# Normalized int4 gated feed-forward layers around an S4 convolution, with residuals

A Trainium2 kernel in Tile, and a series of changes to it. Each change is traced through the code, then its result is given.

The kernel takes 2048 tokens in four blocks of 512 and runs eight jobs from `JOBS`; each job is one gated feed-forward of one block, with `gate_up` (64 steps) and then `down`. Packed int4 weights are unpacked on the Vector engine and stored to the DRAM tiles `w_q` and `wd_q`, for wave 0 before `fast()` and for the rest by hooks of job 0, and `load_w` and `load_down` read them back three steps ahead. Activations are transposed on the Tensor engine by `turn` into a high and a low float32r part of tag `xT`, which has two slots, while partial sums live in PSUM tag `acc` and are rescaled between groups. Hooks stored by step number interleave normalization, weight unpacking, S4 tables and block loads with the matmuls. Data dependencies and slot releases are tracked automatically in the order in which the code writes the instructions, and `in_written_order` additionally fixes the written order on Activation (start only) and on DVE.

## The inputs

The reference program's inputs, by name, type and shape:

~~~text
L0_attn_u: float32 [2, 1024, 1024]
L0_attn_Lambda_ri: float32 [64, 2]
L0_attn_p_ri: float32 [64, 2]
L0_attn_q_ri: float32 [64, 2]
L0_attn_Vc_ri: float32 [64, 64, 2]
L0_attn_Ct_ri: float32 [1, 64, 2]
L0_attn_Bp: float32 [64, 1]
L0_attn_D: float32 [1]
L0_attn_log_step: float32 [1]
L0_ffn_gate_qweight: int32 [128, 2752]
L0_ffn_gate_scales: float32 [8, 2752]
L0_ffn_gate_qzeros: int32 [8, 344]
L0_ffn_gate_g_idx: int32 [1024]
L0_ffn_up_qweight: int32 [128, 2752]
L0_ffn_up_scales: float32 [8, 2752]
L0_ffn_up_qzeros: int32 [8, 344]
L0_ffn_up_g_idx: int32 [1024]
L0_ffn_down_qweight: int32 [344, 1024]
L0_ffn_down_scales: float32 [21, 1024]
L0_ffn_down_qzeros: int32 [21, 128]
L0_ffn_down_g_idx: int32 [2752]
~~~

## The kernel

This version passes the check below. Parts that the changes do not touch are left out, as marked.

~~~python
import math
from contextlib import ExitStack
import concourse.bass as bass
import concourse.tile as tile
from concourse import mybir
from concourse.masks import make_identity
from concourse._compat import with_exitstack
F32 = mybir.dt.float32
BF16 = mybir.dt.bfloat16
I32 = mybir.dt.int32
U8 = mybir.dt.uint8
F32R = mybir.dt.float32r
AF = mybir.ActivationFunctionType
ALU = mybir.AluOpType
AX = mybir.AxisListType
PSUM = bass.MemoryType.PSUM
DRAM = bass.MemoryType.DRAM
P = 128
HID = 1024
INTER = 2752
TOK = 2048
TB = 512
NT = TB // P
NC = HID // P
NF = (INTER + P - 1) // P
GK = 8
GD = 21
TW = 6
WIDE = INTER // P
HALF = INTER - WIDE * P
WAVES = [list(range(3 * w, 3 * w + 3)) for w in range(5)] + [[15, 16], [17, 18], [19, 20]]
STEPS = [(w, g) for w in range(len(WAVES)) for g in range(GK)]
NH = HID // 512
NST = 64
EPS = 1e-5
# ... lines 36 to 38 left out
ROUND = 12582912.0
def width(f):
    return min(P, INTER - f * P)
# ... lines 42 to 69 left out
    c_eight,
    c_shift,
    c_row,
    out,
):
    nc = tc.nc
    def in_written_order(*engines):
        last = {}
        for ins in list(nc.cur_bb.bb.instructions):
            if ins.engine in engines:
                if ins.engine in last:
                    tc.add_manual_dep(
                        ins,
                        last[ins.engine],
                        mybir.DependencyInfo(
                            mybir.DependencyClass.NoSync, mybir.DependencyReason.DATA
                        ),
                        reason="written order",
                    )
                last[ins.engine] = ins.name
    u = u.flatten_outer_dims()
    out = out.flatten_outer_dims()
    const = ctx.enter_context(tc.tile_pool(name="const", bufs=1))
    small = ctx.enter_context(tc.tile_pool(name="small", bufs=2))
    xpool = ctx.enter_context(tc.tile_pool(name="x", bufs=10))
    xtpool = ctx.enter_context(tc.tile_pool(name="xT", bufs=2))
    hpool = ctx.enter_context(tc.tile_pool(name="h", bufs=2 * NF))
    wpool = ctx.enter_context(tc.tile_pool(name="w", bufs=6))
    gpool = ctx.enter_context(tc.tile_pool(name="g", bufs=2))
    ypool = ctx.enter_context(tc.tile_pool(name="y", bufs=4))
    apool = ctx.enter_context(tc.tile_pool(name="acc", bufs=6, space=PSUM))
    ppool = ctx.enter_context(tc.tile_pool(name="ps", bufs=2, space=PSUM))
    dpool = ctx.enter_context(tc.tile_pool(name="dram", bufs=1, space=DRAM))
    def bank(name):
        return ppool.tile([P, 512], F32, tag="ps", name=name)
    def acc(name):
        return apool.tile([P, 512], F32, tag="acc", name=name)
    def t4(name):
        return xpool.tile([P, HID], F32, tag="x", name=name)
    def t2(name, dt=F32):
        return hpool.tile([P, 512], dt, tag="h", name=name)
    ident = const.tile([P, P], F32, tag="ident", name="ident")
    make_identity(nc, ident)
    row_t = const.tile([P, 1], F32, tag="row", name="row_t")
    shift_t = const.tile([P, 1], I32, tag="shift", name="shift_t")
    x = {}
    ln = {}
    def load_x(b, src):
        x[b] = []
        for t in range(NT):
            xt = t4(f"x_{b}_{t}")
            nc.sync.dma_start(xt, src[t])
            x[b].append(xt)
    def rows_of(dram, b):
        return [dram[bass.ds(b * TB + t * P, P), :] for t in range(NT)]
    def moments(b, k, then=None):
        name = f"{b}_{k}"
        stats = small.tile([P, NT, 2, 6], F32, tag="stats", name=f"stats_{name}")
        mv = small.tile([P, NT, 2], F32, tag="mv", name=f"mv_{name}")
        for t in range(NT):
            for i in range(2):
                nc.vector.bn_stats(stats[:, t, i, :], x[b][t][:, bass.ts(i, 512)])
            nc.vector.bn_aggr(mv[:, t, :], stats[:, t, :, :].rearrange("p a s -> p (a s)"))
            if then:
                then(t, mv[:, t, 0:1])
        ve = small.tile([P, NT], F32, tag="ve", name=f"ve_{name}")
        nc.vector.tensor_scalar(ve, mv[:, :, 1], EPS, None, ALU.add)
        r = small.tile([P, NT], F32, tag="r", name=f"r_{name}")
        half = small.tile([P, NT], I32, tag="half", name=f"half_{name}")
        nc.vector.tensor_scalar(half, ve.bitcast(I32), 1, None, ALU.logical_shift_right)
        nc.vector.tensor_scalar(
            r.bitcast(I32), half, -1.0, float(0x5F3759DF), ALU.mult, ALU.add
        )
        ln[b] = (mv, ve, r)
    def deviations(b, k, sign=1.0):
        mv, ve, r = ln.pop(b)
        e = small.tile([P, NT], F32, tag="e", name=f"e_{b}_{k}")
        for three in (3.0, 12.0, 768.0):
            nc.vector.tensor_tensor(e, r, r, ALU.mult)
            nc.vector.tensor_tensor(e, e, ve, ALU.mult)
            nc.vector.scalar_tensor_tensor(r, e, three, r, ALU.subtract, ALU.mult)
        nc.vector.tensor_scalar(r, r, -sign / 8192, None, ALU.mult)
        for t in range(NT):
            ln[b, t] = (mv[:, t, 0:1], r[:, t : t + 1], k)
    def normalized(b, t):
        m, r, k = ln[b, t]
        n = t4(f"xn_{b}_{k}_{t}")
        nc.vector.tensor_scalar(n, x[b][t], m, r, ALU.subtract, ALU.mult)
        return n
    def turned(n, half, name, bank=bank):
        ps = bank(name)
        for k in range(4):
            nc.tensor.transpose(ps[:, bass.ts(k, P)], n[:, bass.ts(4 * half + k, P)], ident)
        return ps.rearrange("p (c t) -> p c t", c=4)
    pieces = {}
    def turn(b, t, n, half, bank=bank):
        k = ln[b, t][2]
        if b not in pieces:
            pieces[b] = [
                xtpool.tile([P, NC, TB], F32R, tag="xT", name=f"xT{w}_{b}_{k}") for w in ("h", "l")
            ]
        hi, lo = (a[:, 4 * half : 4 * half + 4, bass.ts(t, P)] for a in pieces[b])
        ps = turned(n, half, f"pt_{b}_{k}_{t}_{half}", bank)
        nc.scalar.copy(hi, ps)
        nc.vector.tensor_tensor(lo, ps, hi.bitcast(F32), ALU.subtract)
    UNITS = 2 * WIDE + 1
    rat = const.tile([P, UNITS, GK], F32, tag="rat", name="rat")
    ratd = const.tile([P, NC, GD], F32, tag="ratd", name="ratd")
    s_gu = const.tile([P, UNITS, GK], F32, tag="s_gu", name="s_gu")
    s_dn = const.tile([P, NC, GD], F32, tag="s_dn", name="s_dn")
    z_dram = dpool.tile([2 * GK, INTER], BF16, tag="z", name="z_dram")
    zd_dram = dpool.tile([GD, HID], BF16, tag="zd", name="zd_dram")
    ok = const.tile([P, 8], F32, tag="ok", name="ok")
    flag = const.tile([1, 1], I32, tag="flag", name="flag")
    SEG = 8
    SEGD = 4
    def zero_points():
        n, nd = INTER // 8 // SEG, HID // 8 // SEGD
        z = t2("zq").bitcast(I32)[:, : n + nd]
        nc.gpsimd.memset(z, 0)
        for i, src in enumerate((gate_qz, up_qz)):
            own = slice(GK * SEG * i, GK * SEG * (i + 1))
            nc.scalar.dma_start(z[own, :n], src.rearrange("g (s n) -> (g s) n", s=SEG))
        nc.scalar.dma_start(z[: GD * SEGD, n:], down_qz.rearrange("g (s n) -> (g s) n", s=SEGD))
        zi = t4("zi").bitcast(I32)[:, : 8 * (n + nd)]
        for k in range(8):
            nc.vector.tensor_scalar(
# ... lines 197 to 202 left out
            )
        tab = t2("ztab").bitcast(BF16)[:, : 8 * (n + nd)]
        nc.vector.tensor_scalar(tab, zi, 1.0, None, ALU.add)
        nc.scalar.dma_start(z_dram.rearrange("g (s n) -> (g s) n", s=SEG), tab[:, : 8 * n])
        nc.scalar.dma_start(
            zd_dram.rearrange("g (s n) -> (g s) n", s=SEGD), tab[: GD * SEGD, 8 * n :]
        )
    def inverse(inv, s, name):
        sq = t2(f"sq_{name}")[:, : s.shape[1]]
        nc.vector.tensor_tensor(sq, s, s, ALU.mult)
        nc.vector.scalar_tensor_tensor(inv, sq, 2.0**-60, s, ALU.is_lt, ALU.add)
        nc.vector.reciprocal(inv, inv)
    def scale_rows(k0, k1, queue=nc.sync):
        n = k1 - k0
        row = t4(f"srow_{k0}") if n > 4 else t2(f"srow_{k0}")
        for m, src in enumerate((gate_s, up_s)):
            queue.dma_start(row[m * GK : (m + 1) * GK, : n * P], src[:, k0 * P : k1 * P])
        return row
    def scales(k0, k1, row):
        n = k1 - k0
        ps = bank(f"ps_s{k0}")
        u0, u1 = 2 * k0, 2 * k1
        for k in range(n):
            nc.tensor.transpose(
                ps[:, bass.ts(k, 2 * GK)], row[: 2 * GK, bass.ts(k, P)], ident[: 2 * GK, : 2 * GK]
            )
        if k1 == WIDE:
            row = t2("srow_half")
            for m, src in enumerate((gate_s, up_s)):
                nc.sync.dma_start(row[:GK, m * HALF : (m + 1) * HALF], src[:, WIDE * P :])
            nc.tensor.transpose(ps[:, bass.ts(2 * n, GK)], row[:GK, :P], ident[:GK, :GK])
            u1 = UNITS
        s = s_gu[:, u0:u1]
        flat = lambda a: a.rearrange("p u g -> p (u g)")
        nc.vector.tensor_copy(flat(s), ps[:, : (u1 - u0) * GK])
        inv = t2(f"inv_{k0}")[:, : (u1 - u0) * GK]
        inverse(inv, flat(s), k0)
        own = rat[:, u0:u1]
        inv = inv.rearrange("p (u g) -> p u g", g=GK)
        nc.vector.tensor_tensor(own[:, :, : GK - 1], s[:, :, : GK - 1], inv[:, :, 1:], ALU.mult)
        nc.vector.tensor_copy(own[:, :, GK - 1 :], s[:, :, GK - 1 :])
    def scales_down():
        ps = bank("ps_d")
        for i in range(2):
            row = t2(f"drow_{i}")
            nc.sync.dma_start(row[:GD], down_s[:, bass.ts(i, 512)])
            for k in range(4):
                nc.tensor.transpose(
                    ps[:, bass.ts(4 * i + k, GD)], row[:GD, bass.ts(k, P)], ident[:GD, :GD]
                )
        n = NC * GD
# ... lines 254 to 262 left out
    def in_range(s, col):
        n = s.shape[1]
        sq = t2(f"rs_{col}")[:, :n]
        nc.vector.tensor_tensor(sq, s, s, ALU.mult)
        for k, (op, lim) in enumerate(((ALU.is_ge, 2.0**-60), (ALU.is_le, 2.0**60))):
            t = t2(f"rg_{col}_{k}")[:, :n]
            nc.vector.tensor_scalar(t, sq, lim, None, op)
            nc.vector.tensor_reduce(ok[:, col + k : col + k + 1], t, AX.X, ALU.min)
    def in_order():
# ... lines 272 to 288 left out
        want = small.tile([32, 1], F32, tag="want", name="want")
# ... lines 290 to 295 left out
        all_ok = small.tile([P, 1], F32, tag="all_ok", name="all_ok")
        nc.vector.tensor_reduce(all_ok, ok[:, 0:6], AX.X, ALU.min)
        ps = bank("ps_ok")
        nc.tensor.matmul(ps[:1, :1], all_ok, ok[:, 6:7], start=True, stop=True)
        nc.vector.tensor_scalar(flag, ps[:1, :1], P - 0.5, None, ALU.is_lt)
    def units(w):
        got = [2 * f + i for i in range(2) for f in WAVES[w]]
        return got + [2 * WIDE] * (w == len(WAVES) - 1)
    width_of = lambda w: len(units(w)) * P
    w_q = [
        dpool.tile([HID, width_of(w)], F32, tag=f"wq{w}", name=f"wq{w}") for w in range(len(WAVES))
    ]
    wd_q = [dpool.tile([INTER, 512], F32, tag=f"wdq{a}", name=f"wdq{a}") for a in range(NH)]
    def columns(w):
        f0, f1 = WAVES[w][0], WAVES[w][-1] + 1
        got = [(i, f0 * P, f1 * P) for i in range(2)]
        if w == len(WAVES) - 1:
            got += [(i, WIDE * P, INTER) for i in range(2)]
        o = 0
        for i, lo, hi in got:
            yield slice(o, o + hi - lo), i, lo, hi
            o += hi - lo
    first_tile = wpool.tile([P, width_of(0)], F32R, tag="w", name="w_0_0")
    packed = {}
    NIBBLES = 0x0F0F0F0F
    def fetch(w):
        raw = t4(f"raw_{w}").bitcast(I32)[:, : width_of(w)]
        for own, i, lo, hi in columns(w):
            nc.sync.dma_start(raw[:, own], (gate_qw, up_qw)[i][:, lo:hi])
        packed[w] = [raw, None]
    def fetch_zeros(w):
        z = t2(f"z_{w}").bitcast(BF16)[:, : width_of(w)]
        for own, i, lo, hi in columns(w):
            src = z_dram[GK * i : GK * i + GK, lo:hi]
            nc.sync.dma_start(z[:, own], src.unsqueeze(1).to_broadcast([GK, 16, hi - lo]))
        packed[w][1] = z
    def bytes_of(raw, even):
        nc.vector.tensor_scalar(even, raw, NIBBLES, None, ALU.bitwise_and)
        nc.vector.tensor_scalar(raw, raw, 4, NIBBLES, ALU.logical_shift_right, ALU.bitwise_and)
        view = lambda a: a.bitcast(U8).rearrange("p (n k) -> p k n", k=4)
        return view(even), view(raw)
    def split(w):
        raw = packed[w][0]
        even = t4(f"even_{w}").bitcast(I32)[:, : width_of(w)]
        packed[w][0] = bytes_of(raw, even)
    def dequantize(w, j):
        parts, z = packed[w]
        q = wpool.tile([P, width_of(w)], F32R, tag="w", name=f"q_{w}_{j}")
        src = parts[j % 2][:, j // 2, :]
        nc.vector.tensor_tensor(q, src, z, ALU.subtract)
        dst = w_q[w].rearrange("(r j) n -> j r n", j=8)[j]
        if w == 0:
            nc.scalar.dma_start(first_tile[j:P:8].bitcast(F32), q[: P // 8].bitcast(F32))
        nc.sync.dma_start(dst, q.bitcast(F32))
        if j == 7:
            packed.pop(w)
    def fetch_down(a, rt):
        n = min(P, INTER // 8 - rt * P)
        cs = bass.ts(a, 512)
        both = t4(f"rawd_{a}_{rt}").bitcast(I32)[:n].rearrange("p (i n) -> p i n", i=2)
        nc.sync.dma_start(both[:, 0], down_qw[rt * P : rt * P + n, cs])
        z = t4(f"zd_{a}_{rt}").bitcast(BF16)[:n, :512]
        g0 = 8 * rt
        full = min(8, GD - g0)
        src = zd_dram[g0 : g0 + full, cs]
        nc.sync.dma_start(z[: 16 * full], src.unsqueeze(1).to_broadcast([full, 16, 512]))
        if n > 16 * full:
            rest = n - 16 * full
            nc.sync.dma_start(z[16 * full :], zd_dram[GD - 1 : GD, cs].to_broadcast([rest, 512]))
        packed[a, rt] = (both, z)
    def split_down(a, rt):
        both, z = packed[a, rt]
        packed[a, rt] = (bytes_of(both[:, 0], both[:, 1]), z)
    def dequantize_down(a, rt, j):
        parts, z = packed[a, rt]
        n = z.shape[0]
        q = wpool.tile([P, 512], F32R, tag="w", name=f"qd_{a}_{rt}_{j}")[:n]
        nc.vector.tensor_tensor(q, parts[j % 2][:, j // 2, :], z, ALU.subtract)
        rows = wd_q[a][8 * P * rt : 8 * P * rt + 8 * n]
        nc.sync.dma_start(rows.rearrange("(r j) n -> j r n", j=8)[j], q.bitcast(F32))
        if j == 7:
            packed.pop((a, rt))
    def first_weights(up, dn, at):
        for w in range(1, len(WAVES)):
            s0 = 8 * w - 12
            at(up, max(0, s0 - 3), lambda w=w: (fetch(w), fetch_zeros(w)))
            at(up, max(0, s0 - 1), lambda w=w: split(w))
            for j in range(8):
                s = s0 + j if w > 1 else (1, 2, 2, 3, 3, 3, 4, 4)[j]
                at(up, s, lambda w=w, j=j: dequantize(w, j))
        s0 = len(STEPS) - 12
        when = lambda n: (up, s0 + n) if n < 12 else (dn, (5 * (n - 12)) // 6)
        for n in range(6 * 8):
            k, j = divmod(n, 8)
            a, rt = divmod(k, 3)
            if j == 0:
                at(*when(max(0, n - 3)), lambda a=a, rt=rt: fetch_down(a, rt))
                at(*when(max(0, n - 1)), lambda a=a, rt=rt: split_down(a, rt))
            at(*when(n), lambda a=a, rt=rt, j=j: dequantize_down(a, rt, j))
    AHEAD = 3
    def load_w(j, s):
        if j == s == 0:
            return first_tile
        w, g = STEPS[s]
        t = wpool.tile([P, width_of(w)], F32R, tag="w", name=f"w_{j}_{s}")
        nc.sync.dma_start(t.bitcast(F32), w_q[w][bass.ts(g, P), :])
        return t
    def load_down(j, a, f):
        t = wpool.tile([P, 512], F32R, tag="w", name=f"wd_{j}_{a}_{f}")
        m = width(f)
        for o in range(0, P, m):
            nc.sync.dma_start(t[o : o + m].bitcast(F32), wd_q[a][f * P : f * P + m, :])
        return t
    h = {}
    def scaled(on_act, dst, src, sc):
        if on_act:
            nc.scalar.activation(dst, src, AF.Copy, scale=sc)
        else:
            nc.vector.tensor_tensor(dst, src, sc.to_broadcast([P, TB]), ALU.mult)
    def gate_up(j, b, hooks):
        hi, lo = pieces[b]
        ps = {}
        ready = {s: load_w(j, s) for s in range(AHEAD)}
        for s, (wi, g) in enumerate(STEPS):
            if s + AHEAD < len(STEPS):
                ready[s + AHEAD] = load_w(j, s + AHEAD)
            for hook in hooks.get(s, ()):
                hook()
            w = ready.pop(s)
            fs = WAVES[wi]
            n = len(fs)
            order = [(2 * f + i, i * n + u) for u, f in enumerate(fs) for i in range(2)]
            if wi == len(WAVES) - 1:
                order.append((2 * WIDE, 2 * n))
            for pos, (unit, col) in enumerate(order):
                if g == 0:
                    ps[unit] = acc(f"pg_{j}_{unit}")
                p = ps[unit]
                for k, part in enumerate((lo, hi)):
                    nc.tensor.matmul(
                        p,
                        w[:, bass.ts(col, P)],
                        part[:, g, :],
                        start=(g == 0 and k == 0),
                        stop=(g == GK - 1 and k == 1),
                        skip_group_check=True,
                    )
                if g < GK - 1:
                    on_act = unit % 2 == 0 or (j == 0 and pos == 1 and g % 4 < 3)
                    if unit == 2 * WIDE:
                        on_act = g % 2 == 0
                    scaled(on_act, p, p, rat[:, unit, g : g + 1])
                elif unit == 2 * WIDE:
                    gated_half(j, ps.pop(unit))
                elif unit % 2:
                    gated(j, unit // 2, ps.pop(unit - 1), ps.pop(unit))
        pieces.pop(b)
    def gated(j, f, pg, pu):
        g = gpool.tile([P, TB], F32, tag="g", name=f"g_{j}_{f}")
        nc.scalar.activation(g, pg, AF.Silu, scale=rat[:, 2 * f, GK - 1 :])
        hf = gpool.tile([P, TB], F32, tag="hf", name=f"hf_{j}_{f}")
        last = rat[:, 2 * f + 1, GK - 1 :]
        nc.vector.scalar_tensor_tensor(hf, pu, last, g, ALU.mult, ALU.mult)
        hi = hpool.tile([P, TB], F32R, tag="h", name=f"hh_{j}_{f}")
        nc.gpsimd.tensor_copy(hi, hf)
        lo = hpool.tile([P, TB], F32R, tag="h", name=f"hl_{j}_{f}")
        nc.gpsimd.tensor_tensor(lo, hf, hi.bitcast(F32), ALU.subtract)
        h[f] = (hi, lo)
    def gated_half(j, p):
        last = rat[:, 2 * WIDE, GK - 1 :]
        low, high = slice(0, HALF), slice(HALF, P)
        g = gpool.tile([P, TB], F32, tag="g", name=f"g_{j}_half")
        nc.scalar.activation(g[high], p[low], AF.Silu, scale=last[low])
        hf = gpool.tile([P, TB], F32, tag="hf", name=f"hf_{j}_half")
        nc.vector.scalar_tensor_tensor(hf[high], p[high], last[high], g[high], ALU.mult, ALU.mult)
        both = hpool.tile([P, TB], F32R, tag="h", name=f"hb_{j}")
        nc.vector.tensor_copy(both[high], hf[high])
        nc.vector.tensor_tensor(both[low], hf[high], both[high].bitcast(F32), ALU.subtract)
        h[WIDE] = (both,)
    yT = {}
    def down(j, b, hooks):
        steps = [(a, f) for a in range(NH) for f in range(NF)]
        ready = {d: load_down(j, *steps[d]) for d in range(AHEAD)}
        for d, (a, f) in enumerate(steps):
# ... lines 480 to 486 left out
            for c in range(4):
# ... lines 488 to 499 left out
                elif f == NF - 1:
                    y = ypool.tile([P, TB], F32, tag="y", name=f"y_{j}_{a}_{c}")
# ... lines 502 to 504 left out
    def back(b, a, t):
        ps = bank(f"pb_{b}_{a}_{t}")
        for c in range(4):
            nc.tensor.transpose(ps[:, bass.ts(c, P)], yT[a, c][:, bass.ts(t, P)], ident)
        part = x[b][t][:, bass.ts(a, 512)]
        nc.vector.tensor_tensor(part, part, ps, ALU.add)
    toeplitz = const.tile([P, HID], F32, tag="toeplitz", name="toeplitz")
    k_dram = dpool.tile([1, P - 1 + HID], F32, tag="k", name="k_dram")
    s4 = {}
    def s4_poles():
# ... lines 515 to 517 left out
        def tiny(n=1, dt=F32):
            used[0] += n
            return free[:, used[0] - n : used[0]].bitcast(dt)
# ... lines 521 to 529 left out
        nc.sync.dma_start(ls, log_step.partition_broadcast(P))
        rows = [t4("s4_sin"), t4("s4_cos")]
        for i in range(2):
            nc.sync.dma_start(rows[i], c_rows[i].partition_broadcast(P))
        sn, cs = rows
        yield
        y, n, r, e = tiny(), tiny(), tiny(), tiny()
        nc.vector.tensor_scalar(y, ls, -1.0, None, ALU.mult)
        nc.vector.tensor_scalar(n, y, LOG2E, ROUND, ALU.mult, ALU.add)
        nc.vector.tensor_scalar(n, n, -ROUND, None, ALU.add)
        nc.vector.scalar_tensor_tensor(r, n, -LN2_HI, y, ALU.mult, ALU.add)
        nc.vector.scalar_tensor_tensor(r, n, -LN2_LO, r, ALU.mult, ALU.add)
        nc.vector.tensor_scalar(e, r, 1.0 / math.factorial(8), 1.0 / math.factorial(7), ALU.mult, ALU.add)
        yield
        for k in range(6, -1, -1):
            nc.vector.tensor_scalar(e, e, r, 1.0 / math.factorial(k), ALU.mult, ALU.add)
        nc.vector.tensor_scalar(n, n, 128.0, 0.0, ALU.add, ALU.max)
        pw = tiny(1, I32)
        nc.vector.tensor_scalar(pw, n, 255.0, float(1 << 23), ALU.min, ALU.mult)
        alpha = tiny()
        nc.vector.tensor_tensor(alpha, e, pw.bitcast(F32), ALU.mult)
        yield
        neg = tiny(2)
        nc.vector.tensor_scalar(neg, vec[:, 0, :], -1.0, None, ALU.mult)
        dr = t4("s4_dr")
        nc.scalar.activation(dr, cs, AF.Copy, scale=neg[:, 0:1])
        di = sn
        nc.scalar.activation(di, sn, AF.Copy, scale=alpha)
        yield
        nc.vector.scalar_tensor_tensor(di, cs, neg[:, 1:2], di, ALU.mult, ALU.add)
        yield
        den = cs
        nc.vector.tensor_tensor(den, dr, dr, ALU.mult)
        yield
        sq = t4("s4_sq")
        nc.vector.tensor_tensor(sq, di, di, ALU.mult)
        yield
        nc.vector.tensor_tensor(den, den, sq, ALU.add)
        for c in range(NC):
            yield
            nc.vector.reciprocal(den[:, bass.ts(c, P)], den[:, bass.ts(c, P)])
        poles = sq
        yield
        nc.vector.tensor_tensor(poles[0:NST], dr[0:NST], den[0:NST], ALU.mult)
        yield
        nc.vector.tensor_tensor(poles[NST:P], di[NST:P], den[NST:P], ALU.mult)
        s4["poles"] = poles
        yield
        prod = vc[:, 2:4, :].rearrange("p c m -> p (c m)")[:, : 2 * NST].rearrange(
            "p (c m) -> p c m", c=2
        )
        nc.vector.tensor_tensor(
            prod,
            vcr.rearrange("p (m c) -> p c m", c=2),
# ... lines 584 to 587 left out
        nc.vector.tensor_reduce(bv, prod, AX.X, ALU.add)
        v = tiny(8).rearrange("p (k c) -> p k c", c=2)
        for j, val in enumerate((bv, vec[:, 1, :])):
            swap = tiny(2)
            nc.vector.tensor_copy(swap[:, 0:1], val[:, 1:2])
            nc.vector.tensor_scalar(swap[:, 1:2], val[:, 0:1], -1.0, None, ALU.mult)
            yield
            for i, src in enumerate((3, 2)):
                o = v[:, 2 * i + j, :]
                nc.vector.tensor_scalar(o, val, vec[:, src, 0:1], None, ALU.mult)
                nc.vector.scalar_tensor_tensor(o, swap, vec[:, src, 1:2], o, ALU.mult, ALU.add)
        wv = tiny(8).rearrange("p (k c) -> p k c", c=2)
        nc.vector.tensor_copy(wv[0:NST], v[0:NST])
        nc.vector.tensor_copy(wv[NST:P, :, 0], v[NST:P, :, 1])
        nc.vector.tensor_scalar(wv[NST:P, :, 1], v[NST:P, :, 0], -1.0, None, ALU.mult)
        s4["weights"] = wv.rearrange("p k c -> p (k c)")
    def s4_roots():
        ps = bank("s4_sums")
        for c in range(NC):
            nc.tensor.matmul(
                ps[:, 8 * c : 8 * c + 8],
                s4["poles"][:, bass.ts(c, P)],
                s4["weights"],
                start=True,
# ... lines 612 to 615 left out
        def tiny(n):
            used[0] += n
            return work[:, used[0] - n : used[0]]
        sums = tiny(8 * NC).rearrange("p (c k) -> p c k", k=8)
        nc.vector.tensor_copy(sums.rearrange("p c k -> p (c k)"), ps[:, : 8 * NC])
        half = tiny(2 * NC).rearrange("p (i c) -> p i c", i=2)
        nc.sync.dma_start(half, c_half)
        eight = tiny(2 * 64).rearrange("p (i r c) -> p i r c", i=2, c=NC)
        for i in range(2):
            src = c_eight[i].rearrange("(r v c) -> r v c", r=8, v=8)[:, 0, :]
# ... lines 626 to 629 left out
        def op(o, l, r, f):
            if o not in tmp:
                tmp[o] = tiny(NC)
            nc.vector.tensor_tensor(tmp[o], l, r, f)
            return tmp[o]
        mul, add, sub = ALU.mult, ALU.add, ALU.subtract
        yield
        pr = op("pr", op("m0", a["01r"], a["10r"], mul), op("m1", a["01i"], a["10i"], mul), sub)
        pi = op("pi", op("m0", a["01r"], a["10i"], mul), op("m1", a["01i"], a["10r"], mul), add)
        dr = op("dr", hc, a["11r"], mul)
        nc.vector.tensor_scalar(dr, dr, 1.0, None, add)
        di = op("di", hc, a["11i"], mul)
        sc = op("sc", op("m0", dr, dr, mul), op("m1", di, di, mul), add)
        nc.vector.reciprocal(sc, sc)
        yield
        sc = op("sc", sc, hc, mul)
        nr = op("nr", op("m0", pr, dr, mul), op("m1", pi, di, mul), add)
        ni = op("ni", op("m0", pi, dr, mul), op("m1", pr, di, mul), sub)
        rr = op("qr", a["00r"], op("nr", nr, sc, mul), sub)
        ri = op("qi", a["00i"], op("ni", ni, sc, mul), sub)
        yield
        fr = op("fr", op("m0", hc, rr, mul), op("m1", hs, ri, mul), sub)
        fi = op("fi", op("m0", hc, ri, mul), op("m1", hs, rr, mul), add)
        ec, es = eight[:, 0], eight[:, 1]
        wide = lambda v: v.unsqueeze(1).to_broadcast([P, 8, NC])
        m0, m1 = (tiny(64).rearrange("p (r c) -> p r c", c=NC) for _ in range(2))
        se = tiny(16).rearrange("p (i r) -> p i r", i=2)
        for i, (x0, x1, f) in enumerate(((fr, fi, sub), (fi, fr, add))):
            yield
            nc.vector.tensor_tensor(m0, ec, wide(x0), mul)
            nc.vector.tensor_tensor(m1, es, wide(x1), mul)
            nc.vector.tensor_tensor(m0, m0, m1, f)
            nc.vector.tensor_reduce(se[:, i, :], m0, AX.X, add)
        nc.vector.tensor_scalar(se[:, 1, :], se[:, 1, :], -1.0, None, mul)
        s4["se"] = se
    def s4_response():
# ... lines 666 to 710 left out
    def s4_tables():
        yield from s4_poles()
        yield
        yield from s4_roots()
        yield
        s4_response()
        yield
        s4_toeplitz()
# ... lines 719 to 734 left out
    def turn_whole(n, name):
        s = t4(name).rearrange("p (c t) -> p c t", c=NC)
        for half in range(2):
            ps = turned(n, half, f"{name}_{half}")
            dst = s[:, 4 * half : 4 * half + 4, :]
            if half:
                nc.vector.tensor_copy(dst, ps)
            else:
                nc.scalar.copy(dst, ps)
        return s
    def general():
        w_f = [
            dpool.tile([P, 2, NC, width(f)], F32, tag=f"wf{f}", name=f"wf{f}") for f in range(NF)
        ]
        wd_f = [dpool.tile([width(f), HID], F32, tag=f"wdf{f}", name=f"wdf{f}") for f in range(NF)]
        def one_hot(dst, idx_dram, n, groups, packed, name):
            raw = t4(f"ix_{name}")
            i = raw[:, :n].bitcast(I32)
# ... lines 753 to 763 left out
        def gather_table(dst, s_dram, z_dram, groups, n, name):
# ... lines 765 to 768 left out
            z = small.tile([P, P], I32, tag="z", name=f"z_{name}")[96:P, : n // 8]
# ... lines 770 to 783 left out
        def table(s_dram, z_dram, groups, n, name):
            tab = t2(f"tab_{name}").bitcast(BF16)
            gather_table(tab[:, :n], s_dram, z_dram, groups, n, name)
            return tab
# ... lines 788 to 868 left out
        def packed_rows(n, t, xt, name):
            for half in range(2):
                ps = bank(f"{name}_{t}_{half}")
                for k in range(4):
                    src = n.rearrange("p (r j) -> p j r", j=NC)[:, 4 * half + k, :]
                    nc.tensor.transpose(ps[:, bass.ts(k, P)], src, ident)
                for k in range(4):
                    nc.vector.tensor_copy(xt[4 * half + k][:, bass.ts(t, P)], ps[:, bass.ts(k, P)])
        def feed_forward(b, k):
# ... lines 878 to 883 left out
            for f in range(NF):
# ... lines 885 to 898 left out
                g = gpool.tile([P, TB], F32, tag="g", name=f"gf_{b}_{k}_{f}")
# ... lines 900 to 934 left out
    x_dram = [dpool.tile([P, HID], F32, tag=f"xs{t}", name=f"xs{t}") for t in range(TOK // P)]
    saved = lambda b: x_dram[b * NT : (b + 1) * NT]
    JOBS = [(0, 1), (1, 1), (0, 3), (1, 3), (2, 1), (3, 1), (2, 3), (3, 3)]
    def fast():
        for j, (b, k) in enumerate(JOBS):
# ... lines 940 to 942 left out
            def at(hooks, s, f):
                hooks.setdefault(s, []).append(f)
            if prev:
# ... lines 946 to 948 left out
                if pk == 1:
# ... lines 950 to 953 left out
                    def norm(t):
                        s4n[t] = normalized(pb, t)
                    def swap(t):
                        s4x[t] = turn_whole(s4n.pop(t), f"st_{pb}_{t}")
                    def conv(t):
                        s = s4x.pop(t)
                        convolve(pb, t, lambda c: s[:, c, :], f"{pb}_{t}")
                    for t in range(NT):
                        at(up, late + 8 + 4 * t, lambda t=t: norm(t))
                        at(up, late + 10 + 4 * t, lambda t=t: swap(t))
                        at(up, late + 12 + 4 * t, lambda t=t: conv(t))
                    at(up, late + 27, lambda: moments(pb, 3))
                    at(up, late + 28, lambda: deviations(pb, 3))
                    def save():
                        for t, dst in enumerate(saved(pb)):
                            nc.sync.dma_start(dst, x[pb][t])
                    at(up, late + 28, save)
                else:
                    def store():
                        for t, dst in enumerate(rows_of(out, pb)):
                            nc.sync.dma_start(dst, x[pb][t])
                        x.pop(pb)
                    at(up, 4, store)
            if j == 0:
                for s, k0, k1 in ((2, 3, 11), (12, 11, 19), (20, 19, WIDE)):
                    at(up, s, lambda k0=k0, k1=k1: scales(k0, k1, scale_rows(k0, k1)))
                at(up, 28, scales_down)
                for t in range(NT):
                    at(up, t, lambda t=t: turn(0, t, first[t], 1))
                first_weights(up, dn, at)
            if j == 1:
                tables = s4_tables()
                for s in range(2, 42):
                    at(up, s, lambda: next(tables, None))
            if j == 2:
                at(up, 30, in_order)
            if after:
                ab, ak = after
                if ak == 1:
                    at(up, 55 if j == 0 else 6, lambda: load_x(ab, rows_of(u, ab)))
                    stage, o = (dn, 0) if j == 0 else (up, 44)
                    at(stage, o, lambda: moments(ab, 1))
                    at(stage, o + 1, lambda: deviations(ab, 1))
                an = {}
                def anorm(t):
                    an[t] = normalized(ab, t)
                o = 3 if j == 0 else 0
                for t in range(NT):
                    at(dn, o + 1 + 4 * t, lambda t=t: anorm(t))
                    at(dn, o + 2 + 4 * t, lambda t=t: turn(ab, t, an[t], 0))
                    at(dn, o + 4 + 4 * t, lambda t=t: turn(ab, t, an[t], 1))
            at(dn, 21, lambda: load_x(b, rows_of(u, b) if k == 1 else saved(b)))
            for t in range(NT):
                at(dn, NF + 5 + 4 * t, lambda t=t: back(b, 0, t))
            gate_up(j, b, up)
            down(j, b, dn)
        b = JOBS[-1][0]
        for t, dst in enumerate(rows_of(out, b)):
            back(b, 1, t)
            nc.sync.dma_start(dst, x[b][t])
    zero_points()
    x[0] = [t4(f"x_0_{t}") for t in range(NT)]
    for t, src in enumerate(rows_of(u, 0)):
        nc.sync.dma_start(x[0][t], src)
        if t == 1:
            fetch(0)
    fetch_zeros(0)
    srow = scale_rows(0, 3, nc.scalar)
    first = []
    def less_mean(t, m):
        n = t4(f"xn_0_1_{t}")
        nc.scalar.activation(n, x[0][t], AF.Identity, bias=m, scale=-1.0)
        first.append(n)
        if t == 1:
            split(0)
    moments(0, 1, less_mean)
    deviations(0, 1, -1.0)
    for i in range(8):
        dequantize(0, i)
    scales(0, 3, srow)
    for t in range(NT + 1):
        if t < NT:
            nc.scalar.activation(first[t], first[t], AF.Copy, scale=ln[0, t][1])
        if t:
            turn(0, t - 1, first[t - 1], 0, acc)
    in_written_order(mybir.EngineType.Activation)
    x.pop(0)
    fast()
    in_written_order(mybir.EngineType.DVE)
    x.clear()
    other = nc.values_load(flag)
    with tc.If(other > 0):
        general()
_INS = [
    "L0_attn_u",
# ... lines 1049 to 1069 left out
_OUTS = [((2, 1024, 1024), "float32")]
def _constants():
    import numpy as _np
    L = HID
# ... lines 1074 to 1093 left out
def kernel(**inputs):
# ... lines 1095 to 1103 left out
    for name, a in given.items():
        arrays[f"in_{name}_dram"] = a
        args.append(
            nc.dram_tensor(
# ... lines 1108 to 1110 left out
    for i, (shape, dtype) in enumerate(_OUTS):
        dt = _mybir.dt.from_np(_np.dtype(dtype))
        args.append(nc.dram_tensor(f"out_{i}_dram", shape, dt, kind="ExternalOutput").ap())
# ... lines 1114 to 1119 left out
~~~

## The check

Each version is built for the chip and then run in the instruction-level simulator with its race detector on. The run must end, and the outputs must be finite and agree with the reference within bounds. A version can fail by a data race (a PSUM bank conflict among them), a semaphore race, a deadlock, NaN or inf, wrong values, a read of memory that it has not written, or a refusal by the build. The simulator fills memory that was never written with NaN and refuses most reads of bytes that still belong to an earlier tile. Tile gives a tile its slot at its first write; tiles of one tag take their slots in the order in which the code first writes them, while other ready work may be reordered; a deadlock over slots is found when the kernel is built.

## Change 1, to the kernel above

~~~diff
--- before.py
+++ after.py
@@ -212,14 +212,11 @@
         nc.vector.tensor_tensor(sq, s, s, ALU.mult)
         nc.vector.scalar_tensor_tensor(inv, sq, 2.0**-60, s, ALU.is_lt, ALU.add)
         nc.vector.reciprocal(inv, inv)
-    def scale_rows(k0, k1, queue=nc.sync):
+    def scales(k0, k1, queue=nc.sync):
         n = k1 - k0
         row = t4(f"srow_{k0}") if n > 4 else t2(f"srow_{k0}")
         for m, src in enumerate((gate_s, up_s)):
             queue.dma_start(row[m * GK : (m + 1) * GK, : n * P], src[:, k0 * P : k1 * P])
-        return row
-    def scales(k0, k1, row):
-        n = k1 - k0
         ps = bank(f"ps_s{k0}")
         u0, u1 = 2 * k0, 2 * k1
         for k in range(n):
@@ -229,7 +226,7 @@
         if k1 == WIDE:
             row = t2("srow_half")
             for m, src in enumerate((gate_s, up_s)):
-                nc.sync.dma_start(row[:GK, m * HALF : (m + 1) * HALF], src[:, WIDE * P :])
+                queue.dma_start(row[:GK, m * HALF : (m + 1) * HALF], src[:, WIDE * P :])
             nc.tensor.transpose(ps[:, bass.ts(2 * n, GK)], row[:GK, :P], ident[:GK, :GK])
             u1 = UNITS
         s = s_gu[:, u0:u1]
@@ -344,9 +341,9 @@
         src = parts[j % 2][:, j // 2, :]
         nc.vector.tensor_tensor(q, src, z, ALU.subtract)
         dst = w_q[w].rearrange("(r j) n -> j r n", j=8)[j]
+        nc.sync.dma_start(dst, q.bitcast(F32))
         if w == 0:
-            nc.scalar.dma_start(first_tile[j:P:8].bitcast(F32), q[: P // 8].bitcast(F32))
-        nc.sync.dma_start(dst, q.bitcast(F32))
+            nc.sync.dma_start(first_tile[j:P:8].bitcast(F32), q[: P // 8].bitcast(F32))
         if j == 7:
             packed.pop(w)
     def fetch_down(a, rt):
@@ -976,7 +973,7 @@
                     at(up, 4, store)
             if j == 0:
                 for s, k0, k1 in ((2, 3, 11), (12, 11, 19), (20, 19, WIDE)):
-                    at(up, s, lambda k0=k0, k1=k1: scales(k0, k1, scale_rows(k0, k1)))
+                    at(up, s, lambda k0=k0, k1=k1: scales(k0, k1))
                 at(up, 28, scales_down)
                 for t in range(NT):
                     at(up, t, lambda t=t: turn(0, t, first[t], 1))
@@ -1018,7 +1015,6 @@
         if t == 1:
             fetch(0)
     fetch_zeros(0)
-    srow = scale_rows(0, 3, nc.scalar)
     first = []
     def less_mean(t, m):
         n = t4(f"xn_0_1_{t}")
@@ -1026,11 +1022,12 @@
         first.append(n)
         if t == 1:
             split(0)
+        if t == 2:
+            scales(0, 3, nc.scalar)
     moments(0, 1, less_mean)
     deviations(0, 1, -1.0)
     for i in range(8):
         dequantize(0, i)
-    scales(0, 3, srow)
     for t in range(NT + 1):
         if t < NT:
             nc.scalar.activation(first[t], first[t], AF.Copy, scale=ln[0, t][1])
~~~

The change folds `scale_rows` into `scales`, calls `scales(0, 3, nc.scalar)` from `less_mean` at `t == 2`, and issues the `first_tile` copy on `nc.sync` after the store to `w_q`. Two things are to be checked: whether the written order of Activation and DVE instructions around the moved `scales` call can always be satisfied, and whether `first_tile` holds all its rows before its first matmul.

`less_mean` issues its activation and then, at `t == 2`, calls `scales(0, 3, nc.scalar)`, whose two row copies Activation issues. They stand after the activation of tile 2 and before that of tile 3. They read inputs and fill `srow_0`, a `t2` tile because `n` is 3, one of tag `h`'s 44 slots. Three transposes wait for the copies, and DVE's `tensor_copy` waits for the transposes. The activation of tile 2 needs `x[0][2]`, `mv[:, 2, 0:1]`, which DVE wrote before, and a slot of tag `x`; the eleventh tile of that tag is `xn_0_1_3`, and `zi` was last read before it, to form `tab`. Each edge leads to an earlier written instruction, so both chains can be satisfied.

Each `dequantize(0, j)` copies `q[: P // 8]`, 16 rows, to `first_tile[j:P:8]`. Eight calls cover 128 rows, and `(r j)` with `r` below 16 gives rows 0 to 127 of `w_q[0]`, the rows of step 0. All eight are written before `fast()`, so the first matmul depends on every one. The wait is for completion, not queue position, which the Trainium skill's page "DMA: Bandwidth & Descriptors" requires. Both copies only read `q`, so their mutual order does not matter.

Verdict: it passes the check.

Result: the version passed the check.

## Change 2, on top of change 1

~~~diff
--- before.py
+++ after.py
@@ -73,20 +73,6 @@
     out,
 ):
     nc = tc.nc
-    def in_written_order(*engines):
-        last = {}
-        for ins in list(nc.cur_bb.bb.instructions):
-            if ins.engine in engines:
-                if ins.engine in last:
-                    tc.add_manual_dep(
-                        ins,
-                        last[ins.engine],
-                        mybir.DependencyInfo(
-                            mybir.DependencyClass.NoSync, mybir.DependencyReason.DATA
-                        ),
-                        reason="written order",
-                    )
-                last[ins.engine] = ins.name
     u = u.flatten_outer_dims()
     out = out.flatten_outer_dims()
     const = ctx.enter_context(tc.tile_pool(name="const", bufs=1))
@@ -172,6 +158,10 @@
         ps = turned(n, half, f"pt_{b}_{k}_{t}_{half}", bank)
         nc.scalar.copy(hi, ps)
         nc.vector.tensor_tensor(lo, ps, hi.bitcast(F32), ALU.subtract)
+    def warm():
+        ps = bank("warm")
+        for _ in range(32):
+            nc.tensor.transpose(ps[:, :P], ident, ident)
     UNITS = 2 * WIDE + 1
     rat = const.tile([P, UNITS, GK], F32, tag="rat", name="rat")
     ratd = const.tile([P, NC, GD], F32, tag="ratd", name="ratd")
@@ -214,7 +204,7 @@
         nc.vector.reciprocal(inv, inv)
     def scales(k0, k1, queue=nc.sync):
         n = k1 - k0
-        row = t4(f"srow_{k0}") if n > 4 else t2(f"srow_{k0}")
+        row = t4(f"srow_{k0}")
         for m, src in enumerate((gate_s, up_s)):
             queue.dma_start(row[m * GK : (m + 1) * GK, : n * P], src[:, k0 * P : k1 * P])
         ps = bank(f"ps_s{k0}")
@@ -312,7 +302,6 @@
         for i, lo, hi in got:
             yield slice(o, o + hi - lo), i, lo, hi
             o += hi - lo
-    first_tile = wpool.tile([P, width_of(0)], F32R, tag="w", name="w_0_0")
     packed = {}
     NIBBLES = 0x0F0F0F0F
     def fetch(w):
@@ -321,7 +310,7 @@
             nc.sync.dma_start(raw[:, own], (gate_qw, up_qw)[i][:, lo:hi])
         packed[w] = [raw, None]
     def fetch_zeros(w):
-        z = t2(f"z_{w}").bitcast(BF16)[:, : width_of(w)]
+        z = t4(f"z_{w}").bitcast(BF16)[:, : width_of(w)]
         for own, i, lo, hi in columns(w):
             src = z_dram[GK * i : GK * i + GK, lo:hi]
             nc.sync.dma_start(z[:, own], src.unsqueeze(1).to_broadcast([GK, 16, hi - lo]))
@@ -342,8 +331,6 @@
         nc.vector.tensor_tensor(q, src, z, ALU.subtract)
         dst = w_q[w].rearrange("(r j) n -> j r n", j=8)[j]
         nc.sync.dma_start(dst, q.bitcast(F32))
-        if w == 0:
-            nc.sync.dma_start(first_tile[j:P:8].bitcast(F32), q[: P // 8].bitcast(F32))
         if j == 7:
             packed.pop(w)
     def fetch_down(a, rt):
@@ -378,7 +365,7 @@
             at(up, max(0, s0 - 3), lambda w=w: (fetch(w), fetch_zeros(w)))
             at(up, max(0, s0 - 1), lambda w=w: split(w))
             for j in range(8):
-                s = s0 + j if w > 1 else (1, 2, 2, 3, 3, 3, 4, 4)[j]
+                s = s0 + j if w > 1 else j // 2
                 at(up, s, lambda w=w, j=j: dequantize(w, j))
         s0 = len(STEPS) - 12
         when = lambda n: (up, s0 + n) if n < 12 else (dn, (5 * (n - 12)) // 6)
@@ -391,8 +378,6 @@
             at(*when(n), lambda a=a, rt=rt, j=j: dequantize_down(a, rt, j))
     AHEAD = 3
     def load_w(j, s):
-        if j == s == 0:
-            return first_tile
         w, g = STEPS[s]
         t = wpool.tile([P, width_of(w)], F32R, tag="w", name=f"w_{j}_{s}")
         nc.sync.dma_start(t.bitcast(F32), w_q[w][bass.ts(g, P), :])
@@ -410,7 +395,7 @@
         else:
             nc.vector.tensor_tensor(dst, src, sc.to_broadcast([P, TB]), ALU.mult)
     def gate_up(j, b, hooks):
-        hi, lo = pieces[b]
+        hi, lo = pieces.pop(b)
         ps = {}
         ready = {s: load_w(j, s) for s in range(AHEAD)}
         for s, (wi, g) in enumerate(STEPS):
@@ -438,7 +423,7 @@
                         skip_group_check=True,
                     )
                 if g < GK - 1:
-                    on_act = unit % 2 == 0 or (j == 0 and pos == 1 and g % 4 < 3)
+                    on_act = unit % 2 == 0 or (j == 0 and pos == 1)
                     if unit == 2 * WIDE:
                         on_act = g % 2 == 0
                     scaled(on_act, p, p, rat[:, unit, g : g + 1])
@@ -446,7 +431,6 @@
                     gated_half(j, ps.pop(unit))
                 elif unit % 2:
                     gated(j, unit // 2, ps.pop(unit - 1), ps.pop(unit))
-        pieces.pop(b)
     def gated(j, f, pg, pu):
         g = gpool.tile([P, TB], F32, tag="g", name=f"g_{j}_{f}")
         nc.scalar.activation(g, pg, AF.Silu, scale=rat[:, 2 * f, GK - 1 :])
@@ -975,8 +959,6 @@
                 for s, k0, k1 in ((2, 3, 11), (12, 11, 19), (20, 19, WIDE)):
                     at(up, s, lambda k0=k0, k1=k1: scales(k0, k1))
                 at(up, 28, scales_down)
-                for t in range(NT):
-                    at(up, t, lambda t=t: turn(0, t, first[t], 1))
                 first_weights(up, dn, at)
             if j == 1:
                 tables = s4_tables()
@@ -1014,29 +996,26 @@
         nc.sync.dma_start(x[0][t], src)
         if t == 1:
             fetch(0)
+    warm()
+    scales(0, 3, nc.scalar)
+    split(0)
     fetch_zeros(0)
     first = []
     def less_mean(t, m):
         n = t4(f"xn_0_1_{t}")
         nc.scalar.activation(n, x[0][t], AF.Identity, bias=m, scale=-1.0)
         first.append(n)
-        if t == 1:
-            split(0)
-        if t == 2:
-            scales(0, 3, nc.scalar)
     moments(0, 1, less_mean)
     deviations(0, 1, -1.0)
     for i in range(8):
         dequantize(0, i)
-    for t in range(NT + 1):
-        if t < NT:
-            nc.scalar.activation(first[t], first[t], AF.Copy, scale=ln[0, t][1])
-        if t:
-            turn(0, t - 1, first[t - 1], 0, acc)
-    in_written_order(mybir.EngineType.Activation)
+    for t in range(NT):
+        nc.scalar.activation(first[t], first[t], AF.Copy, scale=ln[0, t][1])
+        turn(0, t, first[t], 0, acc)
+    for t in range(NT):
+        turn(0, t, first[t], 1)
     x.pop(0)
     fast()
-    in_written_order(mybir.EngineType.DVE)
     x.clear()
     other = nc.values_load(flag)
     with tc.If(other > 0):
~~~

The change drops `in_written_order` and `first_tile`, adds `warm`, moves `z_{w}` and `srow_{k0}` to tag `x`, pops `pieces` at the start of `gate_up`, and reorders the start. Two things are to be checked: whether the ten slots of tag `x` suffice in the new order of first writes, and whether every `turn` into `pieces[0]` for the first job precedes the pop.

Tag `x` is first written in the order `zi`, `x_0_0`, `x_0_1`, `raw_0`, `x_0_2`, `x_0_3`, `srow_0`, `even_0`, `z_0`, `xn_0_1_0` to `xn_0_1_3`. `zi` is last read to form `tab` and `srow_0` by three transposes, so eight tiles are live at `xn_0_1_0`. Each later `xn` tile follows the last read of one `x_0` tile, and the count stays at eight. During job 0's waves, two waves hold at most six tiles and one `srow` makes seven. From step 52 two `rawd` and `zd` pairs and the four tiles of `x[1]` make eight, and the `xn_1_1` tiles and the reloaded `x[0]` in `down` do not raise that count. Ten slots suffice.

Two loops before `fast()` make all eight `turn(0, ...)` calls, which fill chunks 0 to 3 and 4 to 7 of one pair. `hi, lo = pieces.pop(b)` runs inside `fast()`, and no `up` hook calls `turn(0, ...)` any more. Block 1's pair is first written in job 0's `down`, after the last matmul on the old pair. `load_w(0, 0)` reads `w_q[0]` after its eight stores, and `dequantize(1, 7)` at step 3 precedes the load at step 5.

Verdict: it passes the check.

Result: the version passed the check.

## Change 3, on top of change 1

~~~diff
--- before.py
+++ after.py
@@ -378,7 +378,7 @@
             at(up, max(0, s0 - 3), lambda w=w: (fetch(w), fetch_zeros(w)))
             at(up, max(0, s0 - 1), lambda w=w: split(w))
             for j in range(8):
-                s = s0 + j if w > 1 else (1, 2, 2, 3, 3, 3, 4, 4)[j]
+                s = s0 + j if w > 1 else (1, 2, 3, 3, 4, 4, 5, 5)[j]
                 at(up, s, lambda w=w, j=j: dequantize(w, j))
         s0 = len(STEPS) - 12
         when = lambda n: (up, s0 + n) if n < 12 else (dn, (5 * (n - 12)) // 6)
~~~

The change spreads the eight `dequantize(1, j)` calls of the first job over steps 1 to 5 instead of 1 to 4. Two things are to be checked: whether every row of `w_q[1]` that `load_w(0, 8)` reads is written by an earlier instruction, and whether tags `x` and `h` have slots for the tiles of wave 2 while `packed[1]` is still in use.

`STEPS[8]` is `(1, 0)`, and `AHEAD` is 3, so `load_w(0, 8)` is called in step 5. In `gate_up` the line `ready[s + AHEAD] = load_w(j, s + AHEAD)` stands before `for hook in hooks.get(s, ()):`. The new tuple puts `dequantize(1, 6)` and `dequantize(1, 7)` in the hooks of step 5, so their stores are written after that load. Each call stores the rows `(r j)` of its own `j`. Of rows 0 to 127 that the load takes, 16 with `j` equal to 6 and 16 with `j` equal to 7 have no earlier writer. Dependencies follow written order: the load is held by six stores, and the last two stores wait for the load.

The slots hold. At step 5 `raw_1`, `even_1`, `raw_2` and `even_2` use four of tag `x`'s ten, and `z_1` and `z_2` two of tag `h`'s 44.

`w_q[1]` is a fresh DRAM tile, so 32 of the 128 loaded rows are NaN fill. A chip would multiply by whatever that memory held.

Verdict: it produces NaN or inf.

Result: the version produced NaN or inf.

~~~text
NonfiniteError: wq1_103 has 24576 nan elements, 25%
~~~

## Change 4, on top of change 1

~~~diff
--- before.py
+++ after.py
@@ -446,7 +446,6 @@
                     gated_half(j, ps.pop(unit))
                 elif unit % 2:
                     gated(j, unit // 2, ps.pop(unit - 1), ps.pop(unit))
-        pieces.pop(b)
     def gated(j, f, pg, pu):
         g = gpool.tile([P, TB], F32, tag="g", name=f"g_{j}_{f}")
         nc.scalar.activation(g, pg, AF.Silu, scale=rat[:, 2 * f, GK - 1 :])
~~~

The change removes `pieces.pop(b)` from the end of `gate_up`, so entries of `pieces` stay after their job. Two things are to be checked: whether `turn` writes tiles that validly hold their slots when a block returns with `k` equal to 3, and whether the two slots of tag `xT` become free before the next block's tiles are first written.

`JOBS` begins `(0, 1), (1, 1), (0, 3)`. When job 1's `down` calls `turn(0, ...)` with `k` equal to 3, `if b not in pieces:` is false, because entry 0 was never removed. `turn` writes the pair created for `k` equal to 1. A tile keeps its slot until all its accessors have run, so these writes are legal, but the old pair now lives on through job 2's matmuls.

Tag `xT` has two slots, and block 0's pair holds both. Block 1's pair is first written in job 0's `down`, at step 5, by `nc.scalar.copy(hi, ps)`. That copy waits for block 0's `hi` or `lo` to be released. Either release waits for job 1's `turn(0, ...)`, whose DVE subtraction reads that `hi` and writes that `lo`. `in_written_order(mybir.EngineType.DVE)` puts this subtraction behind job 0's subtraction for block 1, which reads block 1's `hi`, the tile the waiting copy must write. The circle is closed with two of two slots held, so no schedule exists.

Verdict: it deadlocks.

Result: the version deadlocked.

~~~text
DeadlockException: Deadlock detected!
Tile xTh_1_1_2163 (needed by I-2170, InstTensorCopy from kernel.py::173) is waiting for a slot of tag 'xT' of pool 'xT' (bufs=2); all of that tag's slots are held by xTh_0_1_254, xTl_0_1_255.
If the tiles on a line above must be live at the same time, raise bufs= for their tag or give some of them another tag.
  line 1110, in kernel: with _tile.TileContext(nc) as tc:
~~~

## Change 5, on top of change 1

~~~diff
--- before.py
+++ after.py
@@ -214,7 +214,7 @@
         nc.vector.reciprocal(inv, inv)
     def scales(k0, k1, queue=nc.sync):
         n = k1 - k0
-        row = t4(f"srow_{k0}") if n > 4 else t2(f"srow_{k0}")
+        row = t4(f"srow_{k0}")
         for m, src in enumerate((gate_s, up_s)):
             queue.dma_start(row[m * GK : (m + 1) * GK, : n * P], src[:, k0 * P : k1 * P])
         ps = bank(f"ps_s{k0}")
@@ -321,7 +321,7 @@
             nc.sync.dma_start(raw[:, own], (gate_qw, up_qw)[i][:, lo:hi])
         packed[w] = [raw, None]
     def fetch_zeros(w):
-        z = t2(f"z_{w}").bitcast(BF16)[:, : width_of(w)]
+        z = t4(f"z_{w}").bitcast(BF16)[:, : width_of(w)]
         for own, i, lo, hi in columns(w):
             src = z_dram[GK * i : GK * i + GK, lo:hi]
             nc.sync.dma_start(z[:, own], src.unsqueeze(1).to_broadcast([GK, 16, hi - lo]))
@@ -378,7 +378,7 @@
             at(up, max(0, s0 - 3), lambda w=w: (fetch(w), fetch_zeros(w)))
             at(up, max(0, s0 - 1), lambda w=w: split(w))
             for j in range(8):
-                s = s0 + j if w > 1 else (1, 2, 2, 3, 3, 3, 4, 4)[j]
+                s = s0 + j if w > 1 else (1, 2, 3, 3, 4, 4, 5, 5)[j]
                 at(up, s, lambda w=w, j=j: dequantize(w, j))
         s0 = len(STEPS) - 12
         when = lambda n: (up, s0 + n) if n < 12 else (dn, (5 * (n - 12)) // 6)
@@ -410,7 +410,7 @@
         else:
             nc.vector.tensor_tensor(dst, src, sc.to_broadcast([P, TB]), ALU.mult)
     def gate_up(j, b, hooks):
-        hi, lo = pieces[b]
+        hi, lo = pieces.pop(b)
         ps = {}
         ready = {s: load_w(j, s) for s in range(AHEAD)}
         for s, (wi, g) in enumerate(STEPS):
@@ -446,7 +446,6 @@
                     gated_half(j, ps.pop(unit))
                 elif unit % 2:
                     gated(j, unit // 2, ps.pop(unit - 1), ps.pop(unit))
-        pieces.pop(b)
     def gated(j, f, pg, pu):
         g = gpool.tile([P, TB], F32, tag="g", name=f"g_{j}_{f}")
         nc.scalar.activation(g, pg, AF.Silu, scale=rat[:, 2 * f, GK - 1 :])
~~~

The change moves `srow_{k0}` and `z_{w}` to tag `x`, delays some `dequantize(1, j)` calls to as late as step 5, and pops `pieces[b]` at the start of `gate_up`. Two things are to be checked: whether the `turn(0, t, first[t], 1)` hooks write the tiles that `gate_up` reads, and whether `w_q[1]` is fully written before `load_w(0, 8)` reads it.

`hi, lo = pieces.pop(b)` runs before the step loop of `gate_up`, while `turn(0, t, first[t], 1)` runs from hooks of steps 0 to 3 inside that loop. At step 0 `if b not in pieces:` is true, so `turn` makes a second pair for block 0. Tag `xT` has two slots, both held by the first pair, which the matmuls read through step 63.

The hook's `nc.scalar.copy(hi, ps)` waits for a slot, and its DVE subtraction waits for that copy. `in_written_order(mybir.EngineType.DVE)` puts step 0's rescale of unit 3 behind the subtraction. Step 1's matmul on unit 3 needs this rescale and reads the first pair, so the pair is never released. The circle is closed.

At least two further faults stand behind it. Chunks 4 to 7 of the first pair have no writer. `load_w(0, 8)` in step 5 also precedes the hooks `dequantize(1, 6)` and `dequantize(1, 7)`. Both need a run to show, and the build finds the circle first.

Verdict: it deadlocks.

Result: the version deadlocked.

~~~text
DeadlockException: Deadlock detected!
Tile xTh_0_1_292 (needed by I-299, InstTensorCopy from kernel.py::173) is waiting for a slot of tag 'xT' of pool 'xT' (bufs=2); all of that tag's slots are held by xTh_0_1_254, xTl_0_1_255.
If the tiles on a line above must be live at the same time, raise bufs= for their tag or give some of them another tag.
  line 1110, in kernel: with _tile.TileContext(nc) as tc:
~~~
